# A change to a kernel

A Trainium2 kernel in raw Bass. Each change is traced through the code before it is run; then its result is given, and at the end why.

## The inputs

From the reference program:

~~~python
kernel_name = 'mk_seq_postln_d2_jaxref_r4_8a5948'
~~~

The reference program's inputs, by name, type and shape:

~~~text
L0_attn_x: float32 [4, 1024, 256]
L0_attn_Wq: float32 [256, 256]
L0_attn_Wk: float32 [256, 256]
L0_attn_Wv: float32 [256, 512]
L0_attn_Wg: float32 [256, 512]
L0_attn_Wgk1: float32 [256, 16]
L0_attn_Wgk2: float32 [16, 256]
L0_attn_bgk2: float32 [256]
L0_attn_Wo: float32 [512, 256]
L0_attn_rms_w: float32 [128]
L0_ffn_ln_gamma: float32 [256]
L0_ffn_ln_beta: float32 [256]
L0_ffn_router_w: float32 [8, 256]
L0_ffn_gate_up_w: float32 [8, 1536, 256]
L0_ffn_down_w: float32 [8, 256, 768]
L0_ffn_shared_gate_up_w: float32 [512, 256]
L0_ffn_shared_down_w: float32 [256, 256]
L1_attn_Wq: float32 [512, 256]
L1_attn_bq: float32 [512]
L1_attn_Wk: float32 [512, 256]
L1_attn_bk: float32 [512]
L1_attn_Wv: float32 [256, 256]
L1_attn_bv: float32 [256]
L1_attn_Wo: float32 [256, 256]
L1_attn_bo: float32 [256]
L1_attn_head_norm_w: float32 [16, 16]
L1_attn_lq1: float32 [16, 16]
L1_attn_lk1: float32 [16, 16]
L1_attn_lq2: float32 [16, 16]
L1_attn_lk2: float32 [16, 16]
L1_ffn_Wr: float32 [256, 8]
L1_ffn_Wi: float32 [8, 256, 256]
L1_ffn_Wo: float32 [8, 256, 256]
~~~

## The kernel

This version passes the check below. Parts that the changes do not touch are left out, as marked.

~~~python
from collections import namedtuple
from contextlib import ExitStack
import numpy as np
import concourse.bass as bass
from concourse import mybir
F32 = mybir.dt.float32
BF16 = mybir.dt.bfloat16
F32R = mybir.dt.float32r
I32 = mybir.dt.int32
U32 = mybir.dt.uint32
NT = 71
ALU = mybir.AluOpType
ACT = mybir.ActivationFunctionType
AX = mybir.AxisListType.X
HALF = (0, 1)
# ... lines 16 to 38 left out
def rows(x):
# ... lines 40 to 51 left out
    return e.activation(dst, tmp, ACT.Exp, scale=-0.5)
# ... lines 53 to 58 left out
def gla(nc, A, K, PS, D, own):
    ctx = ExitStack()
    S = GLA(K.banks[0])
    sb = lambda n, s, d=F32: ctx.enter_context(nc.sbuf_tensor(n, s, d))
# ... lines 63 to 86 left out
    ST8 = sb("S", [128, 2, 2, 4, 128])
# ... lines 88 to 98 left out
    def sp(e):
        for d, n in ((K.EPS, "c_eps"), (K.IDN, "c_idn"), (K.IREV, "c_irev"), (W1, "wgk1")):
            e.dma_start(d[:], A[n]).then_inc(S.g_ld_first, 16)
        e.dma_start(XTS[0][:].rearrange("p k b s -> p (k b) s"), A["xt"][0]).then_inc(S.g_xt0, 16)
        e.dma_start(W2[:], A["wgk2"]).then_inc(S.g_ld_first, 16)
        for n in "qkvg":
            e.dma_start(raw[n], A[f"w{n}0"]).then_inc(S.g_ld_w, 16)
        for d, n in ((TRI, "c_tri"), (MSK, "c_msk"), (RMS, "rms"), (WO, "wo0")):
            e.dma_start(d[:], A[n]).then_inc(S.g_ld_tri, 16)
        e.dma_start(XTS[1][:].rearrange("p k b s -> p (k b) s"), A["xt"][1]).then_inc(S.g_xt1, 16)
        for t in HALF:
            e.dma_start(XS[t][:], x_in[:, :, t, :]).then_inc(xs_ld[t], 16)
        for d, n in ((GAM, "gam"), (BET, "bet"), (RW, "rw")):
            e.dma_start(d[:], A[n]).then_inc(S.g_ld_out, 16)
# ... lines 113 to 116 left out
        for t in range(9):
            if t < 6:
                e.wait_ge(S.xlo, t + 1)
                e.wait_ge(S.pe_x1, t + 1)
                e.dma_start(XTS[t % 2][:].rearrange("p k b s -> p (k b) s"), A["xt"][t + 2]).then_inc(xt_ld[t % 2], 16)
# ... lines 122 to 129 left out
    def pool(e):
        for d, z in ((XG, 1.0), (QG, 0.0), (KZ, 0.0), (AT, 0.0), (ST8, 0.0), (NALL, 0.0)):
            e.memset(d[:], z).then_inc(S.g_cleared, 1)
        for t in range(9):
            u = t - 1
            if t < 8:
                for h in HALF:
# ... lines 137 to 141 left out
                    e.tensor_tensor(KG[:, h, :].rearrange("p (c s) -> p c s", s=64), KD[:, h, :].rearrange("p (c s) -> p c s", s=64),
                                    lastc, ALU.mult).then_inc(S.kg, 1)
                for b in QUAD:
# ... lines 145 to 147 left out
                    e.tensor_tensor(SG[:, b, :], SG[:, b, :], RMS[:], ALU.mult).then_inc(S.sg, 1)
            if t > 0:
# ... lines 150 to 154 left out
                e.tensor_tensor(nav[:, :, u, :], nav[:, :, u, :], BET[:].unsqueeze(1).to_broadcast([128, 4, 256]), ALU.add).then_inc(S.nr, 1)
    def act(e):
        def explog():
            e.preload_act_table_set("natural_log_exp_and_others")
        for t in range(9):
            u = t - 1
            bank = turned[t]
            if t == 0:
                e.wait_ge(S.g_xt0, 16)
                e.activation(XTH[:], XTS[0][:], ACT.Copy).then_inc(S.xhi, 1)
                e.wait_ge(S.g_ld_w, 64)
                for n in "qkvg":
                    e.activation(WH[n][0][:], raw[n], ACT.Copy).then_inc(S.whi, 1)
            if t < 8:
# ... lines 169 to 173 left out
                e.activation(XG[0:16, :], PS[0:16, bank[0], :], ACT.Copy).then_inc(S.xg, 1)
                explog()
                for p in HALF:
                    kb, c = bank[5 + p], slice(512 * p, 512 * p + 512)
# ... lines 178 to 187 left out
                for b in QUAD:
# ... lines 189 to 191 left out
                    e.activation(V[:, b, :], PS[:, bank[(7, 0, 5, 6)[b]], :], ACT.Copy).then_inc(S.vv, 1)
            if t > 0:
                for b in QUAD:
# ... lines 195 to 199 left out
                    e.activation(YT[:, 4 * b:4 * b + 4, :], PS[:, bank[(7, 0, 5, 6)[b]], :].rearrange("p (h s) -> p h s", h=4), ACT.Copy).then_inc(S.yt, 1)
            if t < 8:
                for h in HALF:
                    kb = bank[(7, 0)[h]]
# ... lines 204 to 207 left out
                    e.activation(EP[:, h, :], PS[:, kb, :], ACT.Exp).then_inc(S.ep, 1)
                    if t > 0:
                        e.wait_ge(S.kd, 2 * t)
                    e.activation(EM[:, h, :], PS[:, kb, :], ACT.Exp, scale=-1.0).then_inc(S.em, 1)
# ... lines 212 to 225 left out
            if t < 8:
# ... lines 227 to 232 left out
                if t < 7:
                    e.wait_ge(xt_ld[(t + 1) % 2], nth(t + 1))
                    e.wait_ge(S.pe_g, 4 * t + 4)
                    e.activation(XTH[:], XTS[(t + 1) % 2][:], ACT.Copy).then_inc(S.xhi, 1)
# ... lines 237 to 250 left out
    def dve(e):
        ln_free = [0]
        for t in range(9):
# ... lines 254 to 256 left out
            if t == 0:
                e.wait_ge(S.xhi, 1)
                e.tensor_tensor(XTL[:], XTS[0][:], XTH[:].bitcast(F32), ALU.subtract).then_inc(S.xlo, 1)
                for i, n in enumerate("qkvg"):
                    e.wait_ge(S.whi, i + 1)
                    e.tensor_tensor(WH[n][1][:], raw[n], WH[n][0][:].bitcast(F32), ALU.subtract).then_inc(S.wlo, 1)
            if t < 8:
                for p in HALF:
# ... lines 265 to 268 left out
                    e.scalar_tensor_tensor(out=GG[:, c], in0=PS[:, bank[5 + p], :], scalar=0.0, in1=GA[:, c],
                                           op0=ALU.min, op1=ALU.subtract).then_inc(S.gg, 1)
                for h in HALF:
# ... lines 272 to 287 left out
                    e.tensor_tensor(KD[:, h, :], PS[:, bank[3 + h], :], EM[:, h, :], ALU.mult).then_inc(S.kd, 1)
# ... lines 289 to 317 left out
            if t < 7:
                e.wait_ge(S.xhi, t + 2)
                e.tensor_tensor(XTL[:], XTS[(t + 1) % 2][:], XTH[:].bitcast(F32), ALU.subtract).then_inc(S.xlo, 1)
# ... lines 321 to 325 left out
            def turn_out():
                for k in HALF:
# ... lines 328 to 330 left out
                    e.tensor_copy(NTT[:, k], rows(PS[:, bank[1 + k], :])).then_inc(S.ntt, 1)
            if t < 8:
                for c in HALF:
                    if c == 1 and t > 0:
                        turn_out()
                    for h in HALF:
                        for b in QUAD:
# ... lines 338 to 344 left out
                            e.scalar_tensor_tensor(out=ST8[:, 1 - c, h, b, :], in0=ST8[:, c, h, b, :], scalar=ecol,
                                                   in1=PS[:, bank[5 + h], 128 * b:128 * b + 128], op0=ALU.mult, op1=ALU.add).then_inc(S.ss, 1)
# ... lines 347 to 577 left out
def moe(nc, A, K, PS, D, own, before):
    ctx = ExitStack()
    S = MOE(K.banks[1])
    sb = lambda n, s, d=F32: ctx.enter_context(nc.sbuf_tensor(n, s, d))
# ... lines 582 to 611 left out
    def sp(e):
        leave(e, K, before)
        for d, n in ((SLT, "c_slt"), (CNT, "c_cnt")):
            e.dma_start(d[:], A[n]).then_inc(S.m_ld_cnt, 16)
        for d, n in ((SGU, "sgu"), (SDN, "sdn")):
            e.dma_start(d, A[n]).then_inc(S.m_ld_shared, 16)
        def expert(x, c0=0, c1=4608):
            e.dma_start(WALL[:, 4608 * x + c0:4608 * x + c1], A["we"][x][:, c0:c1]).then_inc(S.m_ld_we, 16)
# ... lines 620 to 665 left out
    def act(e):
        leave(e, K, before)
        def turned(t):
            for k in HALF:
# ... lines 670 to 672 left out
                e.activation(SNT[:, k, :], PS[:, k, :], ACT.Copy).then_inc(S.snt, 1)
# ... lines 674 to 691 left out
        for s in range(NT + 1):
            if s > 0:
# ... lines 694 to 697 left out
                e.activation(HB[:, 768:1536], PS[:, b0:b0 + 2, :].rearrange("p k s -> p (k s)")[:, 0:768], ACT.Copy).then_inc(S.ht, 1)
# ... lines 699 to 704 left out
    def dve(e):
        leave(e, K, before)
        v = Vector(e, own.dve)
        def hidden(t):
            for f in HALF:
# ... lines 710 to 713 left out
                e.tensor_tensor(SHS[:, f, :], PS[:, 3 + 2 * f, :], SU, ALU.mult).then_inc(S.shs, 1)
        def added(t):
            for p in HALF:
                kb = (7, 0)[p] if t == 0 else 6 + p
                e.wait_ge(S.pe_sdn, 2 * t + p + 1)
                e.wait_ge(xr_ld[t % 2], nth(t))
                e.tensor_tensor(XR[t % 2][:, 2 * p:2 * p + 2, :], XR[t % 2][:, 2 * p:2 * p + 2, :],
                                PS[:, kb, :].rearrange("p (b d) -> p b d", b=2), ALU.add).then_inc(S.sxa, 1)
        v.red(C.M1[:], K.LGA[:], ALU.max)
        v.wait()
        e.tensor_tensor(C.LG[:], K.LGA[:], UP8(C.M1[:]), ALU.subtract).then_inc(S.lgs, 1)
# ... lines 725 to 727 left out
        e.tensor_tensor(C.R1[:], C.M2[:], C.M1[:], ALU.subtract).then_inc(S.gap, 1)
# ... lines 729 to 736 left out
        for x in range(8):
            n = own.dve.on(e.tensor_tensor_scan(INC[:, :, x], ONE[:, 0:32], TOT[:, :, x], 0.0, ALU.mult, ALU.add))
# ... lines 739 to 741 left out
        v.put(e.tensor_tensor(C32, INC[:, 31, :].unsqueeze(2).to_broadcast([128, 8, 32]), CNT[:, 0:32].unsqueeze(1).to_broadcast([128, 8, 32]), ALU.is_gt))
        v.red(TL[:], C32, ALU.add)
        v.wait()
        v.put(e.tensor_tensor_scan(IT[:], ONE[:, 0:8], TL[:], 0.0, ALU.mult, ALU.add))
        v.tt(BT[:], IT[:], TL[:], ALU.subtract)
        v.tt(POS, INC[:], TOT, ALU.subtract)
# ... lines 748 to 750 left out
        v.put(e.scalar_tensor_tensor(out=POS, in0=BT[:].unsqueeze(1).to_broadcast([128, 32, 8]), scalar=128.0, in1=POS, op0=ALU.mult, op1=ALU.add))
        for k, oh in enumerate((C.OH, C.LG)):
            v.tt(C.T8[:], oh[:], POS, ALU.mult)
# ... lines 754 to 757 left out
        v.tt(CT, IT[:].unsqueeze(1).to_broadcast([128, 72, 8]), CNT[:, 32:104].unsqueeze(2).to_broadcast([128, 72, 8]), ALU.is_le)
        v.red(TE[:], CT, ALU.add)
        v.wait()
        v.put(e.tensor_scalar(TE[:], TE[:], 7.0, 4608.0, ALU.min, ALU.mult))
# ... lines 762 to 767 left out
        v.tt(GT[1][:], C.R1[:], GT[0][:], ALU.mult)
# ... lines 769 to 779 left out
        for s in range(NT + 1):
            if s < NT:
# ... lines 782 to 787 left out
                e.tensor_tensor(HI, gu[:, 768:1536], SI[:], ALU.mult).then_inc(S.hh, 1)
# ... lines 789 to 795 left out
    def pe(e):
# ... lines 797 to 799 left out
        def turn(t):
            for k in HALF:
                if t > 0:
                    e.wait_ge(S.snt, 2 * t - 1 + k)
                if t == 2 and k == 0:
                    e.wait_ge(S.sxa, 2)
                for b in QUAD:
                    a = e.transpose(PS[:, k, 128 * b:128 * b + 128], nav[:, b, t, 128 * k:128 * k + 128], idn[:])
                a.then_inc(S.pe_snt, 1)
# ... lines 809 to 820 left out
        def down(t):
            e.wait_ge(S.shs, 2 * t + 2)
            for p in HALF:
                kb = (7, 0)[p] if t == 0 else 6 + p
# ... lines 825 to 833 left out
                for j in HALF:
                    b = 2 * p + j
                    for f in HALF:
                        a = e.matmul(PS[:, kb, 256 * j:256 * j + 256], SHS[:, f, 128 * b:128 * b + 128], SDN[:, f, :], start=f == 0, stop=f == 1)
                a.then_inc(S.pe_sdn, 1)
        turn(0)
        up(0)
        turn(1)
# ... lines 842 to 848 left out
        for t in range(1, 8):
            if t < 7:
                turn(t + 1)
# ... lines 852 to 908 left out
def feed(n):
    if n < 6:
        g, i = 0, n
    else:
        g, i = (n - 6) // 7 + 1, (n - 6) % 7
        if g == 8:
            return "turn", 7, 0
        if i == 2:
            return "turn", g - 1, 0
        i -= i > 2
    return ("sum", g, i) if i < 4 else (("root", "norm")[i - 4], g, 0)
def rope(nc, A, K, PS, D, own, before):
    ctx = ExitStack()
    S = ROPE(K.banks[0])
    sb = lambda n, s, d=F32: ctx.enter_context(nc.sbuf_tensor(n, s, d))
# ... lines 924 to 950 left out
    def sp(e):
# ... lines 952 to 955 left out
        for i in HALF:
            e.dma_start(WW[i], A["wqk"][i]).then_inc(S.r_ld_ww, 16)
            e.dma_start(BQK[i], A["bqk_all"][i]).then_inc(S.r_ld_ww, 16)
        for d, n in ((WV1, "wv1"), (BV, "bv"), (BB, "bqk"), (CS[0], "c_cs")):
            e.dma_start(d[:], A[n]).then_inc(S.r_ld_v, 16)
# ... lines 961 to 983 left out
    def pool(e):
# ... lines 985 to 1000 left out
        for i in range(32):
            z = TT[i % NP]
            for h, op in ((0, ALU.subtract), (1, ALU.add)):
# ... lines 1004 to 1007 left out
    def act(e):
        leave(e, K, before)
        def bring(n):
            what, g, _ = feed(n)
# ... lines 1012 to 1014 left out
            if what == "turn":
                c = slice(512 * g, 512 * g + 512)
                for k in HALF:
                    e.wait_ge(S.pe_rx, 2 * g + k + 1)
                    e.activation(XH[:, k, c], PS[:, 6 + k, :], ACT.Copy).then_inc(S.r_xhi, 1)
        def high(i):
# ... lines 1021 to 1023 left out
            e.activation(PP[i % NP][:, 0, :, :], TT[i % NP][:, 0:2, :], ACT.Copy).then_inc(S.r_hi, 1)
# ... lines 1025 to 1033 left out
        for i in HALF:
            e.activation(WWH[i][:], WW[i], ACT.Copy).then_inc(S.r_wwhi, 1)
        e.wait_ge(S.r_mxw, 4)
        n = own.act.on(e.activation(RW[:], MW[:], ACT.Ln, scale=256.0))
        e.wait_ge(own.act.sem, n)
        e.activation(RW[:], RW[:], ACT.Exp, scale=0.5).then_inc(S.r_rtw, 1)
# ... lines 1040 to 1043 left out
        e.activation(CS[1][:], CS[0][:], ACT.Copy, scale=CQ[:, 1:2]).then_inc(S.r_cs, 1)
        e.wait_ge(S.r_cs, 1)
        e.activation(CS[0][:], CS[0][:], ACT.Copy, scale=CQ[:, 0:1]).then_inc(S.r_cs, 1)
        e.activation(WVH[:], WV1[:], ACT.Copy).then_inc(S.r_vhi, 1)
# ... lines 1048 to 1053 left out
    def dve(e):
        leave(e, K, before)
        def bring(n):
            what, g, i = feed(n)
            xs = [X[:, 4 * g + j, :] for j in range(4)]
            if what == "sum":
                t = 4 * g + i
                for k in HALF:
# ... lines 1062 to 1070 left out
                    e.scalar_tensor_tensor(out=X[:, t, :], in0=YG[z][:], scalar=GT[k][:, t:t + 1],
                                           in1=(XL[g % 2][:, i, :], X[:, t, :])[k], op0=ALU.mult, op1=ALU.add).then_inc(S.r_cmb, 1)
# ... lines 1073 to 1078 left out
            if what == "turn":
                c = slice(512 * g, 512 * g + 512)
                for k in HALF:
                    e.wait_ge(S.r_xhi, 2 * g + k + 1)
                    e.tensor_tensor(XO[:, k, c], PS[:, 6 + k, :], XH[:, k, c].bitcast(F32), ALU.subtract).then_inc(S.r_xlo, 1)
        def split_weights(i):
            e.wait_ge(S.r_wwhi, i + 1)
            e.tensor_tensor(WWL[i][:], WW[i], WWH[i][:].bitcast(F32), ALU.subtract).then_inc(S.r_wwlo, 1)
        def low(i):
            e.wait_ge(S.r_hi, i + 1)
            e.tensor_tensor(PP[i % NP][:, 1, :, :], TT[i % NP][:, 0:2, :], PP[i % NP][:, 0, :, :], ALU.subtract).then_inc(S.r_lo, 1)
# ... lines 1090 to 1104 left out
        e.scalar_tensor_tensor(out=K.SCL[:], in0=BD[:, 0:1], scalar=0.25 * 2.0 / LARGEST / LARGEST, in1=BD[:, 1:2], op0=ALU.mult, op1=ALU.mult)
        e.wait_ge(own.dve.sem, n)
        e.tensor_scalar(CQ[:], CQ[:], LARGEST / 2.0 ** 0.5, None, ALU.mult).then_inc(S.r_cq, 1)
# ... lines 1108 to 1110 left out
        e.tensor_tensor(WVL[:], WV1[:], WVH[:].bitcast(F32), ALU.subtract).then_inc(S.r_vlo, 1)
# ... lines 1112 to 1115 left out
        for i in range(32):
            b, qi, c, hf = place(i)
            ka = 2 * (i % 3)
            for h in HALF:
                for o, f in ((0, h), (1, 1 - h)):
# ... lines 1121 to 1124 left out
                    a = e.scalar_tensor_tensor(out=TT[i % NP][:, 2 * o + h, :], in0=PS[:, ka + o, :], scalar=BB[:, qi, 2 * c + o:2 * c + o + 1],
                                               in1=CS[qi][:, f, 512 * hf:512 * hf + 512], op0=ALU.add, op1=ALU.mult)
# ... lines 1127 to 1131 left out
            if i % 4 == 3:
                j = i // 4
                for h in HALF:
# ... lines 1135 to 1139 left out
                    e.tensor_tensor(
                        VS[hf][:, 2 * h:2 * h + 2, 0:272].rearrange("p i (h d) -> p i h d", d=17)[:, :, :, 0:16],
                        PS[:, 6 + h, :].rearrange("p (i h d) -> p i h d", i=2, d=16),
                        BV[:].rearrange("p (h d) -> p h d", d=16).unsqueeze(1).to_broadcast([128, 2, 16, 16]), ALU.add).then_inc(S.r_val, 1)
        low(31)
    def pe(e):
        leave(e, K, before)
        idn = K.IDN
        def bring(n):
            what, g, _ = feed(n)
            if what == "turn":
# ... lines 1151 to 1209 left out
ATT = group("""a_ld_m a_ld_w a_ld_lq a_qk0 a_qk1 a_qk2 a_qk3 a_row0 a_row1 a_row2 a_row3 a_vp0 a_vp1
    pe_mx mx mxc pe_nm mhi mlow pe_sc ex sel pe_av ot0 ot1 pe_hd ohs rcp nlr hd oa sq1 sq2 ms rt osc1 osc2 pe_pj pj pe_op op mv4 rs4 xd
    ones_k lam1 lam2 lamx nlam hnw bo idb mr""")
LAG = 2
MAXUNIT = 2.0 ** 15
def attention(nc, A, K, PS, D, own, before, keep):
    ctx = ExitStack()
    S = ATT(K.banks[1])
    s4 = lambda n, s, d=F32: keep.enter_context(nc.sbuf_tensor(n, s, d))
# ... lines 1219 to 1230 stand in the diff
    RC = s4("RC", [128, 8, 2, 2])
    OH = [s4(f"OH{i}", [128, 8, 2, 2, 17]) for i in range(2)]
    O1, O2 = s4("O1", [128, 8, 2, 16]), s4("O2", [128, 8, 2, 16])
    MS, ML = s4("MS", [128, 128]), s4("ML", [128, 128])
    QS = [sb(f"QS{i}", [128, 2, 1024], F16) for i in range(4)]
# ... lines 1236 to 1241 stand in the diff
    ctx.close()
    qk_ld = (S.a_qk0, S.a_qk1, S.a_qk2, S.a_qk3)
    row_ld = (S.a_row0, S.a_row1, S.a_row2, S.a_row3)
    vp_ld = (S.a_vp0, S.a_vp1)
    last = lambda i, y: (i, y, 128 * (i // 4 * 4), 128 * (i % 4 + 1))
    units = [[(i, y, 0, 512)] for i in range(4, 8) for y in HALF]
    units += [[last(i, y)] for i in (2, 3, 6, 7) for y in HALF]
    units += [[last(i, y) for y in HALF] for i in (1, 5)] + [[last(i, y) for y in HALF for i in (0, 4)]]
    slots = [2 * n + s for n in range(12) for s in HALF if 2 * n + s not in (3, 7, 11, 15, 21)]
    unit_of = dict(zip(slots, range(19)))
    NU = len(units)
# ... lines 1253 to 1255 left out
    turns = {}
    order = []
    def turn(key, sem, value):
        n = len(order)
        turns[key] = (2 * (n % 2), order[n - 2] if n > 1 else None)
        order.append((sem, value))
    for w in range(-2, 32):
# ... lines 1263 to 1282 stand in the diff
    for q in HALF:
        turn(("out", 3, q), S.op, 7 + q)
    pairs_free = order[-2:]
    pv = lambda k: PS[:, k:k + 2, :]
    flat2 = lambda k: pv(k).rearrange("p k s -> p (k s)")
    singles = (4, 5, 6)
    def span(m):
        p, kt = blocks[m % 12]
        q0 = max(128 * kt, 512 * p)
# ... lines 1292 to 1298 stand in the diff
        e.wait_ge(S.ones_k, 8)
        def fetch(v):
            b, g = v // 8, v % 8
            if v > 3:
                e.wait_ge(S.pe_av, 12 * (v - 3))
            for x in HALF:
                for qi, d, both, high in ((0, QS[v % 4], 0, 32), (1, KS[v % 4], 16, 0)):
# ... lines 1306 to 1309 left out
        def put_rows(v):
            e.wait_ge(S.mlow, v + 1)
            for x in HALF:
                for p in HALF:
                    r = 64 * x + 48 + p
                    e.dma_start(QS[v % 4][r:r + 1, :, :], MP[v % 2][16 * x:16 * x + 16, p, :]).then_inc(row_ld[v % 4], 16)
# ... lines 1316 to 1322 left out
        for w in range(-2, 32):
            if w >= 1 and w + 1 < 32:
                put_rows(w + 1)
            if w >= 0 and w + 3 < 32:
                fetch(w + 3)
            if w < 0:
                put_rows(w + 2)
            if w % 8 == 3 and w // 8 < 3:
                values(w // 8 + 1)
    def pool(e):
        before.done(e)
        for i in (1, 3):
            for x in HALF:
                e.memset(KS[i][64 * x + 32:64 * x + 64], MAXUNIT).then_inc(S.ones_k, 1)
        e.wait_ge(S.ones_k, 8)
        e.wait_ge(S.a_ld_w, 48)
        for b in QUAD:
            e.tensor_tensor(X[:, 8 * b:8 * b + 8, :], X[:, 8 * b:8 * b + 8, :], BO[:].unsqueeze(1).to_broadcast([128, 8, 256]), ALU.add).then_inc(S.bo, 1)
        def add_heads(v):
# ... lines 1342 to 1345 left out
            e.tensor_tensor(RC[:, :, :, 1], RC[:, :, :, 1], NL[:, 2 * g:2 * g + 2].unsqueeze(1).to_broadcast([128, 8, 2]), ALU.mult).then_inc(S.nlr, 1)
            if v > 0:
                e.wait_ge(S.oa, v)
            e.tensor_tensor(O1[:], o[:, :, :, 0, 0:16], RC[:, :, :, 0].unsqueeze(3).to_broadcast(b4), ALU.mult)
            e.wait_ge(S.nlr, v + 1)
            e.tensor_tensor(O2[:], o[:, :, :, 1, 0:16], RC[:, :, :, 1].unsqueeze(3).to_broadcast(b4), ALU.mult).then_inc(S.hd, 1)
# ... lines 1352 to 1355 left out
        def square(b, i):
            e.wait_ge(S.oa, 8 * b + 8)
            if b > 0:
                e.wait_ge(S.pe_op, 2 * b)
            else:
                e.wait_ge(S.lam2, 2)
            e.tensor_tensor(OB[:, i, :], OA[b % 2][:, i, :], OA[b % 2][:, i, :], ALU.mult).then_inc(S.sq1, 1)
        def scale(b, i):
            oh = OA[b % 2][:].rearrange("p i (h d) -> p (i h) d", d=16)
# ... lines 1365 to 1383 stand in the diff
        add_heads(31)
        for i in (0, 2, 4, 6):
            square(3, i)
        for i in (0, 2, 4, 6):
            scale(3, i)
    def roots(e, b):
        e.wait_ge(S.ms, b + 1)
        rsqrt(e, own.act, K, MS[:], MS[:], ML[:], 1.0 / 16, 1).then_inc(S.rt, 1)
    def join_out(e, b):
        for k in HALF:
            kb, _ = turns["join", b, k]
            e.wait_ge(S.pe_pj, 2 * b + k + 1)
            e.wait_ge(S.ms, b + 1)
            e.activation(OTT[:, k, :], flat2(kb), ACT.Copy).then_inc(S.pj, 1)
    def root4(e, b, q):
        e.wait_ge(S.mv4, 2 * b + q + 1)
        rsqrt(e, own.act, K, K.RS[:, 0:4], K.MV[:, 0:4, 1], K.LV[:, 0:4], 1.0, 0).then_inc(S.rs4, 1)
    def act(e):
        before.done(e)
# ... lines 1403 to 1409 stand in the diff
        def put_rows(v):
            kb, _ = turns["rows", v]
            e.wait_ge(S.pe_nm, v + 1)
# ... lines 1413 to 1418 stand in the diff
                    m = 12 * w + s // 2
                    p, kt, q0, n = span(m)
                    for x in HALF:
                        i = 48 * w + 2 * s + x
                        e.wait_ge(S.pe_sc, i + 1)
                        if m >= NE:
                            e.wait_ge(S.pe_av, m - NE + 1)
                        elif i == 0:
                            e.wait_ge(S.mr, 1)
                        e.activation(E[:, m % NE, 2 * (s % 2) + x, 0:n], PS[:, singles[i % 3], 0:n], ACT.Exp, scale=K.SCL[:]).then_inc(S.ex, 1)
                    if s == 11:
                        e.wait_ge(S.pe_av, 12 * w + 4)
                        if w > 0:
                            e.wait_ge(S.pe_hd, w)
# ... lines 1433 to 1450 stand in the diff
        take_heads(e, 31)
    def second_half(e, w):
        e.wait_ge(S.pe_av, 12 * w + 12)
        if w > 0:
            e.wait_ge(S.pe_hd, w)
        e.activation(OT[:, 512:1024], PS[:, 7, :], ACT.Copy).then_inc(S.ot1, 1)
    def take_heads(e, v):
        kb, _ = turns["heads", v]
# ... lines 1459 to 1461 left out
        e.activation(OH[v % 2][:].rearrange("p i h m d -> p (i h m) d"), flat2(kb).rearrange("p (j d) -> p j d", d=32)[:, :, 0:17], ACT.Copy).then_inc(S.ohs, 1)
# ... lines 1463 to 1472 left out
    def out_add(e, b, q):
        kb, _ = turns["out", b, q]
        t0 = 8 * b + 4 * q
        e.wait_ge(S.pe_op, 2 * b + q + 1)
        e.wait_ge(S.bo, b + 1)
        e.tensor_tensor(X[:, t0:t0 + 4, :], X[:, t0:t0 + 4, :], pv(kb).rearrange("p k (i d) -> p (k i) d", i=2), ALU.add).then_inc(S.op, 1)
        e.wait_ge(S.op, 2 * b + q + 1)
        layernorm_stats(e, own.dve, K.ST, K.MV, [X[:, t0 + i, :] for i in range(4)]).then_inc(S.mv4, 1)
    def norm_x(e, b, q):
        xs = [X[:, 8 * b + 4 * q + i, :] for i in range(4)]
        e.wait_ge(S.rs4, 2 * b + q + 1)
        layernorm_apply(e, K, xs, xs)[-1].then_inc(S.xd, 1)
    def dve(e):
        before.done(e)
        for i in (0, 2):
            for x in HALF:
                e.memset(KS[i][64 * x + 32:64 * x + 64], MAXUNIT).then_inc(S.ones_k, 1)
        e.wait_ge(S.a_ld_lq, 16)
        n = own.dve.on(e.tensor_tensor(LQ[:, 0, :], LQ[:, 0, :], LQ[:, 1, :], ALU.mult))
        e.tensor_tensor(LQ[:, 2, :], LQ[:, 2, :], LQ[:, 3, :], ALU.mult).then_inc(S.lam2, 1)
# ... lines 1493 to 1497 left out
        n = own.dve.on(e.scalar_tensor_tensor(out=NL[:], in0=L2[:], scalar=-li, in1=L1[:], op0=ALU.add, op1=ALU.subtract))
        e.wait_ge(own.dve.sem, n)
        e.wait_ge(S.a_ld_w, 48)
        for k in HALF:
            e.tensor_scalar(WO1[:, k, :], WO1[:, k, :], HN[:, k:k + 1], 1.0 - li, ALU.mult, ALU.mult).then_inc(S.hnw, 1)
        def maximum(v, s):
            u = unit_of[s]
            parts = units[u]
            i, y, c0, n = parts[0]
            kb, _ = turns["max", v, s]
            nm = NM[v % 2][:, int(i > 3 and c0 == 0)]
            e.wait_ge(S.pe_mx, NU * v + u + 1)
            if v > 1 and u == 0:
                e.wait_ge(S.pe_nm, v - 1)
            both = nm.rearrange("p x y i -> p (x y) i")
            if len(parts) == 1:
                src, dst = pv(kb)[:, :, 0:n], nm[:, :, y, i]
            elif len(parts) == 2:
                src, dst = flat2(kb).rearrange("p (j s) -> p j s", j=4), both[:, :, i]
# ... lines 1517 to 1527 stand in the diff
            e.tensor_tensor(nm[:, 0, :, 4:8], nm[:, 0, :, 4:8], nm[:, 1, :, 4:8], ALU.max).then_inc(S.mxc, 1)
        for w in range(-2, 32):
            for s in range(24):
                if w + 2 < 32 and s in unit_of:
# ... lines 1532 to 1551 stand in the diff
        e.wait_ge(*free)
        e.wait_ge(S.ot0, v + 1)
        e.wait_ge(S.ot1, v + 1)
        for i in range(8):
            a = e.transpose(PS[:, kb + i // 4, 128 * (i % 4):128 * (i % 4) + 128], OT[:, 128 * i:128 * i + 128], K.IDN[:])
        a.then_inc(S.pe_hd, 1)
    def pe_join(e, b):
        for k in HALF:
            kb, free = turns["join", b, k]
# ... lines 1561 to 1564 left out
            for i in range(8):
                a = e.transpose(PS[:, kb + i // 4, 128 * (i % 4):128 * (i % 4) + 128], OA[b % 2][:, i, 128 * k:128 * k + 128], K.IDN[:])
            a.then_inc(S.pe_pj, 1)
    def pe_out(e, b, q):
        kb, free = turns["out", b, q]
        e.wait_ge(*free)
        e.wait_ge(S.pj, 2 * b + 2)
        e.wait_ge(S.hnw, 2)
        for i in QUAD:
            t = 4 * q + i
            o = PS[:, kb + i // 2, 256 * (i % 2):256 * (i % 2) + 256]
            for k in HALF:
                a = e.matmul(o, OTT[:, k, 128 * t:128 * t + 128], WO1[:, k, :], start=k == 0, stop=k == 1)
        a.then_inc(S.pe_op, 1)
    def pe(e):
        before.done(e)
        def products(m, half):
# ... lines 1582 to 1597 left out
            c0, c1 = (256 * half, min(n, 256 * half + 256))
            for jj in QUAD:
                hd = 2 * g + jj // 2
                a = e.matmul(PS[32 * jj:32 * jj + 32, 7, 512 - n + c0:512 - n + c1], VP[b % 2][:, kt, 17 * hd:17 * hd + 32],
                             E[:, m % NE, jj, c0:c1], start=kt == 0 and half == 0, stop=True, skip_group_check=True)
            if c1 == n:
                a.then_inc(S.pe_av, 1)
        def maximum(v, s):
            parts = units[unit_of[s]]
            kb, free = turns["max", v, s]
            q, k = QS[v % 4], KS[v % 4]
# ... lines 1609 to 1632 stand in the diff
            e.wait_ge(*free)
            e.wait_ge(S.mxc, v + 1)
# ... lines 1635 to 1640 stand in the diff
                    y = s % 2
                    for x in HALF:
                        i = 48 * w + 2 * s + x
                        r = slice(64 * x, 64 * x + 50)
                        if i > 2:
                            e.wait_ge(S.ex, i - 2)
                        e.wait_ge(row_ld[w % 4], 64 * (w // 4 + 1))
                        if i == 0:
# ... lines 1649 to 1669 stand in the diff
            products(m, 0)
            products(m, 1)
        pe_heads(e, 31)
    stage = namedtuple("Stage", "pe dve act pool sp")(pe, dve, act, pool, sp)
    parts = dict(S=S, OA=OA, OB=OB, MS=MS, turns=turns, pairs_free=pairs_free, roots=roots, join_out=join_out, root4=root4, means=means, out_add=out_add,
                 norm_x=norm_x, pe_heads=pe_heads, pe_join=pe_join, pe_out=pe_out)
    return stage, namedtuple("Parts", parts)(**parts)
MIX = group("""x_ld_w x_ld_r x_st0 x_st1 pe_tx tx zhi zlo pe_jn chi clo pe_lg2 lgs2 probs2 wts1 wts2 comb pe_y yadd mv5 rs5 yn""")
def mix(nc, A, K, PS, D, own, out, at, keep):
    S = MIX(K.banks[2])
    T = at.S
    X, OA, OB = K.X, at.OA, at.OB
    sb = lambda n, s, d=F32: keep.enter_context(nc.sbuf_tensor(n, s, d))
# ... lines 1683 to 1707 left out
    def sp(e):
        e.wait_ge(T.pe_av, 384)
        e.dma_start(RW2[:], A["wr2"]).then_inc(S.x_ld_r, 16)
        for x in range(8):
            e.dma_start(WI[:, x], A["wi"][x]).then_inc(S.x_ld_w, 16)
            e.dma_start(WO2[:, x], A["wo2"][x]).then_inc(S.x_ld_w, 16)
# ... lines 1714 to 1718 left out
    def act(e):
        def turned(n, k):
            bank, _ = uses["x", n, k]
# ... lines 1722 to 1730 left out
            e.activation(xf[:, k, :], PS[:, bank, :], ACT.Copy).then_inc(S.tx, 1)
            if k == 1:
                e.wait_ge(S.tx, 2 * n + 2)
                e.activation(ZH[:, :, c], xf, ACT.Copy).then_inc(S.zhi, 1)
        def join(x):
            bank, _ = uses["join", x, 0]
            e.wait_ge(S.pe_jn, x + 1)
            e.activation(CH[:, :, x, :], PS[:, bank, :].rearrange("p (m o) -> p m o", m=2), ACT.Copy).then_inc(S.chi, 1)
# ... lines 1739 to 1747 left out
        at.root4(e, 3, 0)
        at.root4(e, 3, 1)
# ... lines 1750 to 1757 left out
    def dve(e):
        v = Vector(e, own.dve)
        def turned(n):
            c = slice(512 * n, 512 * n + 512)
            e.wait_ge(S.zhi, n + 1)
            e.tensor_tensor(ZL[:, :, c], XF[n % 2], ZH[:, :, c].bitcast(F32), ALU.subtract).then_inc(S.zlo, 1)
        def join(x):
            bank, _ = uses["join", x, 0]
            e.wait_ge(S.chi, x + 1)
            e.tensor_tensor(CL[:, :, x, :], PS[:, bank, :].rearrange("p (m o) -> p m o", m=2), CH[:, :, x, :].bitcast(F32), ALU.subtract).then_inc(S.clo, 1)
        def square(i):
            e.wait_ge(T.oa, 32)
            e.wait_ge(T.pe_op, 6)
            e.tensor_tensor(OB[:, i, :], OA[1][:, i, :], OA[1][:, i, :], ALU.mult).then_inc(T.sq2, 1)
        def scale(i):
            oh = OA[1][:].rearrange("p i (h d) -> p (i h) d", d=16)
            e.wait_ge(T.rt, 4)
            e.tensor_tensor(oh[:, 16 * i:16 * i + 16, :], oh[:, 16 * i:16 * i + 16, :],
                            at.MS[:, 16 * i:16 * i + 16].unsqueeze(2).to_broadcast([128, 16, 16]), ALU.mult).then_inc(T.osc2, 1)
        for n in range(6):
            turned(n)
            join(n)
            if n in (1, 2):
                square(4 * n - 3)
                square(4 * n - 1)
                if n == 2:
                    at.means(e, 3)
            if n in (4, 5):
                scale(4 * n - 15)
                scale(4 * n - 13)
        join(6)
        join(7)
        at.out_add(e, 3, 0)
        at.norm_x(e, 3, 0)
        at.out_add(e, 3, 1)
        at.norm_x(e, 3, 1)
# ... lines 1794 to 1798 left out
        e.tensor_tensor(C.LG[:], pl, UP8(C.M1[:]), ALU.subtract).then_inc(S.lgs2, 1)
        e.wait_ge(S.probs2, 1)
        choose_after(v, K, C)
        v.tt(C.OH[:], C.OH[:], UP8(C.M1[:]), ALU.mult)
        v.tt(C.LG[:], C.LG[:], UP8(C.M2[:]), ALU.mult)
        v.tt(COMB[:], C.OH[:], C.LG[:], ALU.add)
        v.wait()
        for n in range(8):
            for i in QUAD:
                t = 4 * n + i
                for ep in QUAD:
                    g = 16 * n + 4 * i + ep
                    e.wait_ge(S.pe_y, g + 1)
                    for j in HALF:
                        if 2 * ep + j:
                            v.wait()
                        a = e.scalar_tensor_tensor(out=X[:, t, :], in0=PS[:, g % 7, 256 * j:256 * j + 256], scalar=COMB[:, t, 2 * ep + j:2 * ep + j + 1],
                                                   in1=X[:, t, :], op0=ALU.mult, op1=ALU.add)
# ... lines 1817 to 1828 left out
    def pe(e):
        idn = K.IDN
        def turned(n, k):
            bank, _ = uses["x", n, k]
# ... lines 1833 to 1837 left out
        def join(x):
            bank, _ = uses["join", x, 0]
# ... lines 1840 to 1862 left out
        at.pe_out(e, 3, 0)
        at.pe_out(e, 3, 1)
# ... lines 1865 to 1886 left out
def program(nc, A, out):
    with ExitStack() as ctx:
        PS = ctx.enter_context(nc.psum_tensor("PS", [128, 8, 512], F32))
        sb = lambda n, s, d=F32, c=ctx: c.enter_context(nc.sbuf_tensor(n, s, d))
# ... lines 1891 to 1894 left out
        small.update(NALL=sb("NALL", [128, 32, 256], F32, first), LGA=sb("LGA", [128, 32, 8], F32, first), X=None,
                     banks=[[ctx.enter_context(nc.semaphore(f"s{i}_{j}")) for j in range(n)] for i, n in enumerate((57, 53, 22))],
# ... lines 1897 to 1900 left out
        D = dict(XS=dram("xs_sorted", (128 * NT, 256)), YS=dram("ys_sorted", (128 * NT, 256)), XR=dram("x_resid", (128, 32, 256)),
                 PARTS=dram("parts", (2, 4, 2, 4, 128, 1024), F16), VP=dram("values", (4, 128, 8, 288)))
        D = namedtuple("Dram", D)(**D)
        own = {n: Step(ctx.enter_context(nc.semaphore(f"own_{n}"))) for n in ("dve", "act", "pool")}
        own = namedtuple("Own", own)(**own)
        st_gla = gla(nc, A, K, PS, D, own)
        st_moe = moe(nc, A, K, PS, D, own, st_gla)
        first.close()
        K = K._replace(X=sb("X", [128, 32, 256]))
        st_rope = rope(nc, A, K, PS, D, own, st_moe)
        late = ExitStack()
        st_att, parts = attention(nc, A, K, PS, D, own, st_rope, late)
        st_mix = mix(nc, A, K, PS, D, own, out, parts, late)
        stages = (st_gla, st_moe, st_rope, st_att, st_mix)
        with nc.Block() as block:
            @block.sync
            def _(e):
# ... lines 1918 to 1920 left out
            def _(e):
# ... lines 1922 to 1924 left out
            def _(e):
# ... lines 1926 to 1928 left out
            def _(e):
# ... lines 1930 to 1932 left out
            def _(e):
# ... lines 1934 to 1936 left out
def layout(inputs):
    f = lambda n: np.ascontiguousarray(np.asarray(inputs[n]))
    kc = lambda w: np.ascontiguousarray(w.reshape(-1, 128, w.shape[-1]).transpose(1, 0, 2))
    bc = lambda v, n=128: np.ascontiguousarray(np.broadcast_to(v.reshape(1, -1), (n, v.size)))
    a = {}
    x = f("L0_attn_x")
    a["x"] = np.ascontiguousarray(x.reshape(32, 128, 256).transpose(1, 0, 2))
    a["xt"] = np.ascontiguousarray(x.reshape(4, 8, 128, 2, 128).transpose(1, 4, 3, 0, 2).reshape(8, 128, 8, 128))
    a["wq0"], a["wk0"], a["wv0"], a["wg0"] = (kc(f("L0_attn_W" + n)) for n in "qkvg")
    a["wgk1"] = kc(f("L0_attn_Wgk1"))
    a["wgk2"] = np.concatenate([f("L0_attn_Wgk2"), f("L0_attn_bgk2").reshape(1, 256), np.zeros((111, 256), np.float32)])
    a["wo0"] = kc(f("L0_attn_Wo"))
    a["rms"] = bc(np.tile(f("L0_attn_rms_w"), 4))
    a["gam"], a["bet"] = bc(f("L0_ffn_ln_gamma")), bc(f("L0_ffn_ln_beta"))
    i = np.arange(128)
    same = (i[:, None] // 64) == (i[None, :] // 64)
    up = same & (i[:, None] <= i[None, :])
    a["c_tri"] = up.astype(np.float32) / 16
    a["c_msk"] = up.astype(np.int32)
    a["c_idn"] = np.eye(128, dtype=np.float32)
    a["c_eps"] = np.tile(np.array([1e-5, 1e-6, 1.0, 0.0], np.float32), (128, 1))
    a["c_irev"] = np.tile(np.arange(8, 0, -1).astype(np.float32), (128, 1))
    tk = lambda w: kc(np.ascontiguousarray(w.T))
    a["rw"] = tk(f("L0_ffn_router_w"))
    a["we"] = np.stack([np.concatenate([tk(g).reshape(128, -1), tk(d).reshape(128, -1)], 1)
                        for g, d in zip(f("L0_ffn_gate_up_w"), f("L0_ffn_down_w"))])
    a["c_slt"] = (i[:, None] < i[None, :]).astype(np.float32)
    a["c_cnt"] = np.tile(np.concatenate([128.0 * np.arange(32), np.arange(72)]).astype(np.float32), (128, 1))
    a["sgu"], a["sdn"] = tk(f("L0_ffn_shared_gate_up_w")), tk(f("L0_ffn_shared_down_w"))
    order = np.array([32 * (2 * g + y) + 16 * c + 8 * h + d
# ... lines 1967 to 1970 left out
        w.append(tk(W[order]))
        bb.append(v[order].reshape(4, 128).T)
        ball.append(bc(v))
    a["wqk"], a["bqk_all"] = np.stack(w), np.stack(ball)
    a["bqk"] = np.ascontiguousarray(np.stack(bb, 1))
    inv = (1.0 / np.float32(10000.0) ** (np.arange(8, dtype=np.float32) / np.float32(8))).astype(np.float32)
    ang = (np.arange(1024, dtype=np.float32)[None, :] * inv[:, None]).astype(np.float32)
# ... lines 1978 to 1984 stand in the diff
    a["lam"] = np.ascontiguousarray(np.stack([bc(f("L1_attn_" + n)) for n in ("lq1", "lk1", "lq2", "lk2")], 1))
    a["wr2"] = kc(f("L1_ffn_Wr"))
    a["wi"] = np.stack([tk(w) for w in f("L1_ffn_Wi")])
    a["wo2"] = np.stack([kc(w) for w in f("L1_ffn_Wo")])
    return a
def kernel(**inputs):
    import concourse.bacc as bacc
# ... lines 1992 to 1999 left out
    return np.ascontiguousarray(got.transpose(1, 0, 2).reshape(4, 1024, 256))
~~~

## The check

Each version is built for the chip and then run in the instruction-level simulator with its race detector on. The run must end, and the outputs must be finite and agree with the reference within bounds. A version can fail by a data race, a semaphore race, a deadlock, NaN or inf, wrong values, a read of memory that it has not written, or a refusal by the build. The simulator fills memory that was never written with NaN and refuses most reads of bytes that still belong to an earlier tile.

## Change 1, to the kernel above

~~~diff
--- before.py
+++ after.py
@@ -1219,12 +1219,12 @@
     sb = lambda n, s, d=F32: ctx.enter_context(nc.sbuf_tensor(n, s, d))
     X = K.X
     NE = 4
-    IDB, MR = s4("IDB", [128, 128], BF16), s4("MR", [128, 128], BF16)
     WO1 = s4("WO1", [128, 2, 256])
     BO, HN = s4("BO", [128, 256]), s4("HN", [128, 2])
     L1, L2, NL = s4("L1", [128, 16]), s4("L2", [128, 16]), s4("NL", [128, 16])
     NM = [s4(f"NM{i}", [128, 2, 2, 2, 8]) for i in range(2)]
     MP = [s4(f"MP{i}", [32, 2, 128], F16) for i in range(2)]
+    MT = s4("MT", [32, 128])
     OT = s4("OT", [128, 1024])
     OA = [s4(f"OA{i}", [128, 8, 256]) for i in range(2)]
     OB = s4("OB", [128, 8, 256])
@@ -1236,6 +1236,7 @@
     KS = [sb(f"KS{i}", [128, 2, 1024], F16) for i in range(4)]
     VP = [sb(f"VP{i}", [128, 8, 288]) for i in range(2)]
     E = sb("E", [128, NE, 4, 512])
+    IDB, MR = sb("IDB", [128, 128], BF16), sb("MR", [128, 512], BF16)
     LQ = OB[:].rearrange("p i d -> p (i d)").rearrange("p (a d) -> p a d", d=256)
     OTT = OB[:].rearrange("p i d -> p (i d)").rearrange("p (k s) -> p k s", k=2)
     li = 0.8 - 0.6 * 1.0
@@ -1263,20 +1264,20 @@
         for s in range(24):
             if w + 2 < 32 and s in unit_of:
                 turn(("max", w + 2, s), S.mx, NU * (w + 2) + unit_of[s] + 1)
-            if w >= 1 and s == 2 and w + 1 < 32:
-                turn(("rows", w + 1), S.mlow, w + 2)
+            if w >= 1 and s == 4 and w + 1 < 32:
+                turn(("rows", w + 1), S.mhi, 2 * w + 4)
             if w >= 1 and s == 6:
                 turn(("heads", w - 1), S.ohs, w)
             if tail(w) is not None:
                 b = tail(w)
-                if s == 5:
+                if s == 9:
                     for k in HALF:
                         turn(("join", b, k), S.pj, 2 * b + k + 1)
-                if s in (8, 13):
-                    q = s // 13
+                if s in (12, 17):
+                    q = s // 17
                     turn(("out", b, q), S.op, 2 * b + q + 1)
         if w < 0:
-            turn(("rows", w + 2), S.mlow, w + 3)
+            turn(("rows", w + 2), S.mhi, 2 * w + 6)
     turn(("heads", 31), S.ohs, 32)
     for k in HALF:
         turn(("join", 3, k), S.pj, 7 + k)
@@ -1292,7 +1293,7 @@
         return p, kt, q0, 512 * p + 512 - q0
     def sp(e):
         before.done(e)
-        e.dma_start(E[:, 0, 0, 0:128], A["c_mrc"]).then_inc(S.a_ld_m, 16)
+        e.dma_start(E[:, 0, 0, :], A["c_mrc"]).then_inc(S.a_ld_m, 16)
         for d, n in ((WO1, "wo1"), (BO, "bo"), (HN, "hn")):
             e.dma_start(d[:], A[n]).then_inc(S.a_ld_w, 16)
         e.dma_start(LQ[:, 0:4, :], A["lam"]).then_inc(S.a_ld_lq, 16)
@@ -1365,19 +1366,28 @@
             e.wait_ge(S.rt, b + 1)
             e.tensor_tensor(oh[:, 16 * i:16 * i + 16, :], oh[:, 16 * i:16 * i + 16, :],
                             MS[:, 16 * i:16 * i + 16].unsqueeze(2).to_broadcast([128, 16, 16]), ALU.mult).then_inc(S.osc1, 1)
+        def low_rows(v):
+            e.wait_ge(S.mhi, 2 * v + 2)
+            if v > 1:
+                e.wait_ge(row_ld[v % 4 - 2], 64 * ((v - 2) // 4 + 1))
+            e.tensor_tensor(MP[v % 2][:, 1, :], MT[:], MP[v % 2][:, 0, :], ALU.subtract).then_inc(S.mlow, 1)
+        low_rows(0)
+        low_rows(1)
         for w in range(32):
             for s in range(24):
                 m = 12 * w + s // 2
                 p, kt, q0, n = span(m)
+                if w >= 1 and s == 5 and w + 1 < 32:
+                    low_rows(w + 1)
                 if s % 2 and q0 == 128 * kt:
                     e.wait_ge(S.ex, 4 * m + 4)
                     e.affine_select(out=E[:, m % NE, :, 0:128], in_=E[:, m % NE, :, 0:128], pattern=[[0, 4], [1, 128]],
                                     compare_op=ALU.is_ge, fill=0.0, base=0, channel_multiplier=-1).then_inc(S.sel, 1)
-                if w >= 1 and s == 10:
+                if w >= 1 and s == 12:
                     add_heads(w - 1)
                 if w >= 8 and w % 8 == 0:
-                    if 11 <= s < 19:
-                        square(w // 8 - 1, s - 11)
+                    if 13 <= s < 21:
+                        square(w // 8 - 1, s - 13)
                 if tail(w) is not None and s < 4:
                     scale(tail(w), 2 * s)
                     scale(tail(w), 2 * s + 1)
@@ -1403,7 +1413,7 @@
         e.preload_act_table_set("natural_log_exp_and_others")
         e.activation(IDB[:], K.IDN[:], ACT.Copy).then_inc(S.idb, 1)
         e.wait_ge(S.a_ld_m, 16)
-        e.activation(MR[:], E[:, 0, 0, 0:128], ACT.Copy).then_inc(S.mr, 1)
+        e.activation(MR[:], E[:, 0, 0, :], ACT.Copy).then_inc(S.mr, 1)
         for i, (d, s) in enumerate(((L1, S.lam1), (L2, S.lam2))):
             e.wait_ge(s, (1, 2)[i])
             e.activation(d[:], d[:], ACT.Exp).then_inc(S.lamx, 1)
@@ -1413,6 +1423,9 @@
             if v > 1:
                 e.wait_ge(row_ld[v % 4 - 2], 64 * ((v - 2) // 4 + 1))
             e.activation(MP[v % 2][:, 0, :], PS[0:32, kb, 0:128], ACT.Copy, scale=-1.0 / MAXUNIT).then_inc(S.mhi, 1)
+            if v > 0:
+                e.wait_ge(S.mlow, v)
+            e.activation(MT[:], PS[0:32, kb, 0:128], ACT.Copy, scale=-1.0 / MAXUNIT).then_inc(S.mhi, 1)
         for w in range(-2, 32):
             for s in range(24):
                 if w >= 0:
@@ -1433,18 +1446,18 @@
                         e.activation(OT[:, 0:512], PS[:, 7, :], ACT.Copy).then_inc(S.ot0, 1)
                 if w >= 1 and s == 3:
                     second_half(e, w - 1)
-                if w >= 1 and s == 8:
+                if w >= 1 and s == 7:
                     take_heads(e, w - 1)
                 if w >= 1 and s == 4 and w + 1 < 32:
                     put_rows(w + 1)
-                if w >= 8 and w % 8 == 0 and s == 22:
+                if w >= 8 and w % 8 == 0 and s == 23:
                     roots(e, w // 8 - 1)
                 if tail(w) is not None:
                     b = tail(w)
-                    if s == 5:
+                    if s == 9:
                         join_out(e, b)
-                    if s in (10, 15):
-                        root4(e, b, s // 15)
+                    if s in (14, 19):
+                        root4(e, b, s // 19)
             if w < 0:
                 put_rows(w + 2)
         second_half(e, 31)
@@ -1517,11 +1530,6 @@
             else:
                 src, dst = flat2(kb).rearrange("p (j t s) -> p j t s", j=4, t=2), both[:, :, 0:8:4]
             e.tensor_reduce(dst, src, AX, ALU.max).then_inc(S.mx, 1)
-        def put_rows(v):
-            kb, _ = turns["rows", v]
-            e.wait_ge(S.mhi, v + 1)
-            e.scalar_tensor_tensor(out=MP[v % 2][:, 1, :], in0=PS[0:32, kb, 0:128], scalar=-1.0 / MAXUNIT, in1=MP[v % 2][:, 0, :],
-                                   op0=ALU.mult, op1=ALU.subtract).then_inc(S.mlow, 1)
         def combine(v):
             nm = NM[v % 2][:].rearrange("p c x y i -> p c (x y) i")
             e.wait_ge(S.mx, NU * v + NU)
@@ -1532,20 +1540,16 @@
                     maximum(w + 2, s)
                     if unit_of[s] == NU - 1:
                         combine(w + 2)
-                if w >= 1 and s == 2 and w + 1 < 32:
-                    put_rows(w + 1)
-                if w >= 1 and s == 9:
+                if w >= 1 and s == 11:
                     denominators(e, w - 1)
-                if w >= 8 and w % 8 == 0 and s == 20:
+                if w >= 8 and w % 8 == 0 and s == 21:
                     means(e, w // 8 - 1)
                 if tail(w) is not None:
                     b = tail(w)
-                    if s in (8, 13):
-                        out_add(e, b, s // 13)
                     if s in (12, 17):
-                        norm_x(e, b, s // 17)
-            if w < 0:
-                put_rows(w + 2)
+                        out_add(e, b, s // 17)
+                    if s in (16, 21):
+                        norm_x(e, b, s // 21)
         denominators(e, 31)
     def pe_heads(e, v):
         kb, free = turns["heads", v]
@@ -1609,24 +1613,20 @@
             if free:
                 e.wait_ge(*free)
             e.wait_ge(qk_ld[v % 4], 128 * (v // 4 + 1))
+            i, y, c0, n = parts[0]
+            masked = c0 + n == 128 * (i + 1)
+            if masked:
+                if v == 0 and unit_of[s] < 9:
+                    e.wait_ge(S.idb, 1)
+                    e.wait_ge(S.mr, 1)
+                for x in HALF:
+                    e.matmul(PS[:, kb + x, 0:n * len(parts)].rearrange("p (z s) -> p z s", s=n), IDB[:],
+                             MR[:, 512 - n:512].unsqueeze(1).to_broadcast([128, len(parts), n]), start=True, stop=False, skip_group_check=True)
             for z, (i, y, c0, n) in enumerate(parts):
                 for x in HALF:
                     r = slice(64 * x, 64 * x + 48)
-                    a = e.matmul(PS[:, kb + x, n * z:n * z + n], q[r, y, 128 * i:128 * i + 128], k[r, y, c0:c0 + n], start=True, stop=True, skip_group_check=True)
-            if c0 + n < 128 * (i + 1):
-                a.then_inc(S.pe_mx, 1)
-        def masks(v, s):
-            parts = units[unit_of[s]]
-            kb, _ = turns["max", v, s]
-            i, y, c0, n = parts[0]
-            if c0 + n < 128 * (i + 1):
-                return
-            if v == 0 and unit_of[s] < 9:
-                e.wait_ge(S.idb, 1)
-                e.wait_ge(S.mr, 1)
-            for x in HALF:
-                o = PS[:, kb + x, 0:n * len(parts)].rearrange("p (z s) -> p z s", s=n)[:, :, n - 128:n]
-                a = e.matmul(o, IDB[:], MR[:].unsqueeze(1).to_broadcast([128, len(parts), 128]), start=False, stop=True, skip_group_check=True)
+                    a = e.matmul(PS[:, kb + x, n * z:n * z + n], q[r, y, 128 * i:128 * i + 128], k[r, y, c0:c0 + n],
+                                 start=not masked, stop=True, skip_group_check=True)
             a.then_inc(S.pe_mx, 1)
         def put_rows(v):
             kb, free = turns["rows", v]
@@ -1635,6 +1635,8 @@
             e.transpose(PS[0:32, kb, 0:128], NM[v % 2][:, 0].rearrange("p x y i -> p (x y i)"), K.IDN[:]).then_inc(S.pe_nm, 1)
         for w in range(-2, 32):
             for s in range(24):
+                if w + 2 < 32 and s in unit_of:
+                    maximum(w + 2, s)
                 if w >= 0:
                     m = 12 * w + s // 2
                     p, kt, q0, n = span(m)
@@ -1649,21 +1651,18 @@
                             e.wait_ge(S.ones_k, 8)
                         e.matmul(PS[:, singles[i % 3], 0:n], KS[w % 4][r, y, 128 * kt:128 * kt + 128], QS[w % 4][r, y, q0:q0 + n],
                                  start=True, stop=True).then_inc(S.pe_sc, 1)
-                if w + 2 < 32 and s in unit_of:
-                    maximum(w + 2, s)
-                    masks(w + 2, s)
                 if w >= 0 and m >= LAG:
                     products(m - LAG, s % 2)
-                if w >= 1 and s == 2 and w + 1 < 32:
+                if w >= 1 and s == 4 and w + 1 < 32:
                     put_rows(w + 1)
                 if w >= 1 and s == 6:
                     pe_heads(e, w - 1)
                 if tail(w) is not None:
                     b = tail(w)
-                    if s == 5:
+                    if s == 9:
                         pe_join(e, b)
-                    if s in (8, 13):
-                        pe_out(e, b, s // 13)
+                    if s in (12, 17):
+                        pe_out(e, b, s // 17)
             if w < 0:
                 put_rows(w + 2)
         for m in range(384 - LAG, 384):
@@ -1978,7 +1977,7 @@
     row = np.arange(128) // 2 % 8
     a["c_cs"] = np.ascontiguousarray(np.stack([np.cos(ang)[row], np.sin(ang)[row]], 1).astype(np.float32))
     later = np.where(i[None, :] > i[:, None], -1e30, 0.0).astype(np.float32)
-    a["c_mrc"] = later
+    a["c_mrc"] = np.concatenate([np.zeros((128, 384), np.float32), later], 1)
     a["wv1"], a["wo1"] = tk(f("L1_attn_Wv")), tk(f("L1_attn_Wo"))
     a["bv"], a["bo"] = bc(f("L1_attn_bv")), bc(f("L1_attn_bo"))
     a["hn"] = np.ascontiguousarray(f("L1_attn_head_norm_w").reshape(2, 128).T)
~~~

### Trace

1. Hunks in order.
 - Allocation: `IDB`, `MR` leave `s4` for the closing `sb` context; `MR` becomes [128,512]; new `MT` [32,128] F32 in `s4`.
 - Turns: rows move to s==4 with `(S.mhi, 2*w+4)` or `2*w+6`; joins to 9; outs to 12 and 17.
 - SP loads 512 columns of `c_mrc` into `E[:,0,0,:]`.
 - Pool gains `low_rows`; add_heads moves to 12, squares to 13–20.
 - ACT casts 512 columns and adds a copy to `MT` with a second `mhi`; take_heads moves to 7, roots to 23, join_out to 9, root4 to 14/19.
 - DVE loses `put_rows`; denominators move to 11, means to 21, out_add to 12/17, norm_x to 16/21.
 - PE issues the mask first with start=True, products accumulate, and `maximum` precedes scores; rows, join and out move.
 - `layout` widens `c_mrc`.

2. Space and lifetime. `s4` loses 256+256 bytes and gains 512 for `MT`, so tensors placed after it in `late` do not move. `sb` gains 256+1024. The visible attention tensors come to about 160 KB with `X`, against about 208 KB, so growth is small. Could mix overwrite `IDB` or `MR` while in use? Their last read is maximum(31) at w=29. Mix's SP begins with `e.wait_ge(T.pe_av, 384)`, and matmuls complete in program order, so those reads are finished. The remaining mix allocations are left out; its printed engine work follows attention's on the same queues.

3. `MR` contents. The DMA fills `E[:,0,0,:]`, ACT waits `a_ld_m` 16 and casts all 512 columns. The first exp writing E waits `S.mr` 1 at i==0; later exps follow on ACT. `c_mrc` is 384 zero columns plus `later`, 512 in all, matching both slices.

4. Mask shapes. `last(i,y)` gives n=128·(i%4+1) and c0+n=128(i+1), so masked. Units (i,y,0,512), i=4..7, have 512 < 640 at least, so unmasked. For i=3, n=512: `MR[:,0:512]`, mask on the last 128. For i=2, n=384: `MR[:,128:512]`. For i=1 or 5, two parts of 256 fill 512 columns; the last unit has four of 128. No matmul passes one bank.

5. Does accumulation hold? The mask has start=True over columns 0 to n·parts in each of banks kb and kb+1. As the Trainium skill's PSUM page states, this clears the bank's bits and then sets those of the written columns. Products then have `start=not masked`, False, and add in every part; no second start clears a sibling. Unmasked units have one part and start=True. `pe_mx` rises on the last product, once per unit, so `NU*v+u+1` stands. Both matmul forms carry skip_group_check.

6. Are `IDB` and `MR` ready? At v=0 the first masked unit is 8, where `unit_of[s] < 9` makes PE wait `idb` and `mr`; all later mask matmuls follow on PE.

7. `mhi` counts. put_rows(v) gives two increments, ending at 2v+2. For w≥1, v=w+1: 2w+4. For w=-2, v=0: 2, which equals 2w+6; w=-1 gives 4. `low_rows` waits 2v+2. The pair's turn is released only after both ACT reads of PSUM. The removed DVE function took its `mhi v+1` wait with it, and no printed use of the old count remains.

8. `MT` and `MP` hazards. ACT overwrites the single `MT` for v only after `mlow` ≥ v, i.e. Pool's read for v-1 is complete. Pool writes `MP[v%2][:,1]` after row_ld of v-2: v=2 uses index 0 value 64; v=4 uses index -2, i.e. 2, value 64; v=31 uses index 1 value 64·8=512, matching v=29. ACT keeps the same wait for half 0, and row_ld of v-2 implies Pool's earlier read was done, since SP waited `mlow`. Pool's operands are all SBUF, [32,128], so its lack of a PSUM port does not matter. The value is fp32 minus its fp16 rounding, as before.

9. Does the new ring lock at the start? ACT put_rows(1) waits `mlow` 1. Pool reaches `low_rows(0)` after `ones_k` 8 (four its own, four from DVE) and `a_ld_w` 48, none dependent on ACT. PE max(1,s1) is freed by `mhi` 2, max(2,s1) by `mhi` 4. SP then gets `mlow` 1 and 2 and sends both row sets before fetch(3).

10. Middle trip, w=9. PE order: max 0,1,2,4, rows, max 5,6, heads, max 8,9. Rows is freed by max2, max6 by `mhi` 22, heads by max5, max9 by `ohs` 9. ACT's rows at s=4 needs `mlow` 10, given by Pool at w=8, s=5. Pool's `low_rows` at s=5 needs ACT s=4. ACT s=7 take_heads needs PE s=6, before max9. Turn order and PE order agree.

11. Tail trip (`tail` itself is left out). join0 is freed by max8, join1 by max9, max10 by join0, which ACT serves at s=9. max12 is freed by join1; out0 by max10; max14 by out0, DVE s=12. root4 at 14 precedes norm_x at 16; out1 at 17 follows it, so `K.MV` is not overwritten early. max19 waits out1 from DVE s=17, root4 at 19 feeds norm_x at 21. The divisions 12//17, 17//17, 16//21, 21//21, 14//19, 19//19 give 0 and 1 correctly.

12. Does moving maximum ahead of scores lock? It needs only DVE work two turns earlier. DVE s=11 needs `ohs` from ACT s=7, whose scores PE has issued. At w=8, squares run at 13–20, DVE means at 21, ACT roots at 23, scales next trip. Pool's odd-slot select waits exps of its own slot, and PE's maximum at s=22 is freed by DVE s=19. No cycle appears.

13. Last trips. combine(31) is at w=29, rows 31 at w=30, `low_rows(31)` at w=30 s=5. NM reuse: maximum(v), u=0, waits `pe_nm` v-1, supplied by PE at w-1, s=4. The turn total is unchanged.

14. Weighing: no fault is found. The riskiest new access is the single `MT`, rewritten by ACT while Pool may still read; `e.wait_ge(S.mlow, v)` closes it. The mask-first accumulation is closed by `start=not masked`. Residual risk sits in left-out waits and mix allocations. The forecast is a pass.

Verdict before the run: it passes the check (chance of passing: 88 in 100).

### Result

The version passed the check.

## Why change 1 passed

A near version deadlocked:

~~~text
DeadlockException: Deadlock detected!
simulate(): machine quiescent with 29 timeline(s) still parked — deadlock:
  core 0 I-13584: parked on SemWait { wait: SyncWait { sync_type: semaphore, id: 170, ant_name: Some("s1_13"), wait_mode: sem_ge_imm, wait_value: Some(63), wait_reg: None }, receive_overhead_ns: 7 }
  core 0 I-1869: parked on SemWait { wait: SyncWait { sync_type: semaphore, id: 177, ant_name: Some("s1_20"), wait_mode: sem_ge_imm, wait_value: Some(64), wait_reg: None }, receive_overhead_ns: 35 }
[cut]
~~~

From that version to this one (the hunks that bear on the fault; 4 others are left out):

~~~diff
--- before.py
+++ after.py
@@ -1265,5 +1266,5 @@
                 turn(("max", w + 2, s), S.mx, NU * (w + 2) + unit_of[s] + 1)
             if w >= 1 and s == 4 and w + 1 < 32:
-                turn(("rows", w + 1), S.mlow, w + 2)
+                turn(("rows", w + 1), S.mhi, 2 * w + 4)
             if w >= 1 and s == 6:
                 turn(("heads", w - 1), S.ohs, w)
@@ -1366,8 +1367,17 @@
             e.tensor_tensor(oh[:, 16 * i:16 * i + 16, :], oh[:, 16 * i:16 * i + 16, :],
                             MS[:, 16 * i:16 * i + 16].unsqueeze(2).to_broadcast([128, 16, 16]), ALU.mult).then_inc(S.osc1, 1)
+        def low_rows(v):
+            e.wait_ge(S.mhi, 2 * v + 2)
+            if v > 1:
+                e.wait_ge(row_ld[v % 4 - 2], 64 * ((v - 2) // 4 + 1))
+            e.tensor_tensor(MP[v % 2][:, 1, :], MT[:], MP[v % 2][:, 0, :], ALU.subtract).then_inc(S.mlow, 1)
+        low_rows(0)
+        low_rows(1)
         for w in range(32):
             for s in range(24):
                 m = 12 * w + s // 2
                 p, kt, q0, n = span(m)
+                if w >= 1 and s == 5 and w + 1 < 32:
+                    low_rows(w + 1)
                 if s % 2 and q0 == 128 * kt:
                     e.wait_ge(S.ex, 4 * m + 4)
@@ -1414,4 +1424,7 @@
                 e.wait_ge(row_ld[v % 4 - 2], 64 * ((v - 2) // 4 + 1))
             e.activation(MP[v % 2][:, 0, :], PS[0:32, kb, 0:128], ACT.Copy, scale=-1.0 / MAXUNIT).then_inc(S.mhi, 1)
+            if v > 0:
+                e.wait_ge(S.mlow, v)
+            e.activation(MT[:], PS[0:32, kb, 0:128], ACT.Copy, scale=-1.0 / MAXUNIT).then_inc(S.mhi, 1)
         for w in range(-2, 32):
             for s in range(24):
@@ -1434,7 +1447,7 @@
                 if w >= 1 and s == 3:
                     second_half(e, w - 1)
-                if w >= 1 and s == 9:
+                if w >= 1 and s == 7:
                     take_heads(e, w - 1)
-                if w >= 1 and s == 6 and w + 1 < 32:
+                if w >= 1 and s == 4 and w + 1 < 32:
                     put_rows(w + 1)
                 if w >= 8 and w % 8 == 0 and s == 23:
@@ -1442,5 +1455,5 @@
                 if tail(w) is not None:
                     b = tail(w)
-                    if s == 10:
+                    if s == 9:
                         join_out(e, b)
                     if s in (14, 19):
@@ -1533,6 +1541,4 @@
                     if unit_of[s] == NU - 1:
                         combine(w + 2)
-                if w >= 1 and s == 8 and w + 1 < 32:
-                    put_rows(w + 1)
                 if w >= 1 and s == 11:
                     denominators(e, w - 1)
~~~

The riskiest place is a turn released by work that sits behind that turn. PE now runs `maximum(w + 2, s)` before the scores of slot s. Max 6 takes the pair two turns after rows, so it waits for the rows release. Here that release is `turn(("rows", w + 1), S.mhi, 2 * w + 4)`. ACT makes both increments at `s == 4`, and PE has already issued the scores ACT needs there.

In the near version the release was `S.mlow, w + 2`. ACT's copy came at `s == 6`, after slot-6 exps whose scores sit behind max 6. DVE's `put_rows` came at `s == 8`, behind its own maximum for slot 6.

If `group` numbers names in printed order, `s1_13` is `pe_mx`. The value 63 = 19·3+5+1 is then likely DVE's maximum(3, 6) at w=1. `s1_20` is `ex`, and 64 = 4·15+4 is likely Pool's select at s=7, with `ex` stopped at 60. PE itself would want `mlow` 3.

Moving `take_heads` from 9 to 7 and `join_out` from 10 to 9 removes the same kind of loop at max 9 and max 10. The rule is from the code: in-order engine streams and the `order[n - 2]` release.

On a chip. No chip run of this version is shown, and a pass in the simulator leaves that open.

The trace in hindsight. The forecast was right. Steps 10 and 11 decided it: they name the releases of max 6, max 9 and max 10 and place ACT's work before them. Recounted, `mhi` 22, `ohs` 9 and `mlow` 10 at w=9 all hold.

Step 12 is false in "It needs only DVE work two turns earlier". Max 6 needs ACT's `mhi` 2w+4, max 9 needs ACT's `ohs` w, and max 10 on a tail trip needs ACT's `pj`. Step 10 had already supplied the first two and step 11 the third.

Step 14 ranks the `MT` rewrite as riskiest, while the near run shows that the turn releases were the tighter place. Steps 2 and 11 rest partly on left-out lines, the mix allocations and `tail`; the pass settles both for the simulator.

To carry over. When an in-order engine's pair-claiming work is moved ahead of its scores, list every turn's releasing increment and check that the engine making it needs nothing issued after the claim that waits on it.
